# A change to a kernel

A Trainium2 kernel in Tile for eight cores. Each change is traced through the code before it is run; then its result is given, and at the end why.

## The inputs

From the reference program:

~~~python
kernel_name = 'mk_seq_postln_d1_jaxref_r4_92fd38'
_drawn_inputs = setup_float32
def setup_float32(seed: int=0):
    np.random.seed(seed)
    _w = jnp.asarray
    def _L0_attn_setup():
        import jax, jax.numpy as jnp
        import numpy as np
        EMBED_DIM = 256
        PROJ_DIM = 64
        key = jax.random.key(0)
        kx, kq, kk = jax.random.split(key, 3)
        x = jax.random.normal(kx, (8, 1024, EMBED_DIM), dtype=jnp.float32)
        scale = 1.0 / PROJ_DIM ** 0.5
        q_proj = jax.random.normal(kq, (EMBED_DIM, PROJ_DIM), dtype=jnp.float32) * scale
        k_proj = jax.random.normal(kk, (EMBED_DIM, PROJ_DIM), dtype=jnp.float32) * scale
        return {'x': x, 'q_proj': q_proj, 'k_proj': k_proj}
    _L0_attn_in = _L0_attn_setup()
    def _L0_ffn_setup():
        import jax, jax.numpy as jnp
        import numpy as np
        B, S, D, H, E, F, K = (2, 256, 256, 16, 8, 1024, 2)
        EPS = 1e-05
        def _layernorm(x, g, b):
            mu = jnp.mean(x, axis=-1, keepdims=True)
            var = jnp.mean(jnp.square(x - mu), axis=-1, keepdims=True)
            return (x - mu) * jax.lax.rsqrt(var + EPS) * g + b
        key = jax.random.key(0)
        ks = jax.random.split(key, 12)
        w = lambda k, shape: jax.random.normal(k, shape, dtype=jnp.float32) * 0.02
        return {'x': jax.random.normal(ks[0], (B, S, D), dtype=jnp.float32), 'ln1_g': jnp.ones((D,), jnp.float32), 'ln1_b': jnp.zeros((D,), jnp.float32), 'ln2_g': jnp.ones((D,), jnp.float32), 'ln2_b': jnp.zeros((D,), jnp.float32), 'Wq': w(ks[1], (D, D)), 'Wk': w(ks[2], (D, D)), 'Wv': w(ks[3], (D, D)), 'Wo': w(ks[4], (D, D)), 'Wg': w(ks[5], (D, E)), 'W1': w(ks[6], (E, D, F)), 'b1': jnp.zeros((E, F), jnp.float32), 'W2': w(ks[7], (E, F, D)), 'b2': jnp.zeros((E, D), jnp.float32)}
    _L0_ffn_in = _L0_ffn_setup()
    _d = {'L0_attn_x': _L0_attn_in['x'], 'L0_attn_q_proj': _L0_attn_in['q_proj'], 'L0_attn_k_proj': _L0_attn_in['k_proj'], 'L0_ffn_ln1_g': _L0_ffn_in['ln1_g'], 'L0_ffn_ln1_b': _L0_ffn_in['ln1_b'], 'L0_ffn_ln2_g': _L0_ffn_in['ln2_g'], 'L0_ffn_ln2_b': _L0_ffn_in['ln2_b'], 'L0_ffn_Wq': _L0_ffn_in['Wq'], 'L0_ffn_Wk': _L0_ffn_in['Wk'], 'L0_ffn_Wv': _L0_ffn_in['Wv'], 'L0_ffn_Wo': _L0_ffn_in['Wo'], 'L0_ffn_Wg': _L0_ffn_in['Wg'], 'L0_ffn_W1': _L0_ffn_in['W1'], 'L0_ffn_b1': _L0_ffn_in['b1'], 'L0_ffn_W2': _L0_ffn_in['W2'], 'L0_ffn_b2': _L0_ffn_in['b2']}
    _x0 = _d['L0_attn_x']
    _d['L0_attn_x'] = jax.random.normal(jax.random.fold_in(jax.random.key(0), 1), (1, 4096, 256), dtype=_x0.dtype)
    del _x0
    return _d
def setup_float32(seed=0):
    import zlib
    import numpy as np
    out = dict(_drawn_inputs(seed))
    spreads = {'L0_ffn_ln1_g': (1.0, 0.6),
     'L0_ffn_ln1_b': (0.0, 0.8),
     'L0_ffn_ln2_g': (1.0, 0.6),
     'L0_ffn_ln2_b': (0.0, 0.409),
     'L0_ffn_b1': (0.0, 0.618),
     'L0_ffn_b2': (0.0, 0.1)}
    factors = {'L0_ffn_Wq': 8.0, 'L0_ffn_Wk': 8.0}
    for name, (base, spread) in spreads.items():
        noise = np.random.default_rng([zlib.crc32(name.encode()), seed]).standard_normal(out[name].shape)
        drawn = base * np.exp(spread * noise) if base else spread * noise
        out[name] = jnp.asarray(drawn.astype(out[name].dtype))
    for name, factor in factors.items():
        out[name] = (out[name] * factor).astype(out[name].dtype)
    return out
def setup_inputs():
    return {k: jnp.asarray(v).astype(jnp.bfloat16) for k, v in setup_float32(0).items()}
~~~

## The kernel

This version passes the check below. Lines that stand in the diff are not repeated here, as marked.

~~~python
import concourse.bass as bass
import concourse.tile as tile
from concourse import mybir
from concourse.masks import make_identity
BF = mybir.dt.bfloat16
F32 = mybir.dt.float32
U32 = mybir.dt.uint32
ACT = mybir.ActivationFunctionType
ALU = mybir.AluOpType
AX = mybir.AxisListType
GROUPS = [list(range(8))]
EPS = 1e-5
NB = 4
NE = 8
def input_shard_spec():
    return {"L0_attn_x": (None, ("core_a", "core_b", "hbm"), None)}
def kernel(tc, ins, outs):
    nc = tc.nc
    out = outs[0]
    x = ins["L0_attn_x"]
    from contextlib import ExitStack
    with ExitStack() as es:
        const = es.enter_context(tc.sbuf_pool(name="const", bufs=1))
        work = es.enter_context(tc.sbuf_pool(name="work", bufs=2))
        one = es.enter_context(tc.sbuf_pool(name="one", bufs=1))
        pro_cm = tc.sbuf_pool(name="pro", bufs=1)
        pro = pro_cm.__enter__()
        psc = es.enter_context(tc.psum_pool(name="psc", bufs=2))
        pacc = es.enter_context(tc.psum_pool(name="pacc", bufs=1))
        pms = es.enter_context(tc.psum_pool(name="pms", bufs=1))
        nc.scalar.preload_act_table_set("natural_log_exp_and_others")
        def score_tile(shape, dt=F32):
# ... lines 33 to 70 stand in the diff
        nc.vector.memset(tinyb[:], 1e-18)
        epsb = const.tile([128, 1], F32, name="epsb")
        nc.vector.memset(epsb[:], EPS)
        kpad = const.tile([128, 2, 2, 4, 4, 32], BF, name="kpad")
# ... lines 75 to 81 stand in the diff
            for t in range(4):
                nc.tensor.transpose(pt[:, c, t, :], xs[:, t, c * 128 : c * 128 + 128], ident[:])
        nc.vector.tensor_copy(xT[:, 0], pt[:, 0])
        nc.scalar.copy(xT[:, 1], pt[:, 1])
        pk = score_tile([128, 4, 64])
        for t in range(4):
            for c in range(2):
                nc.tensor.matmul(pk[:, t, :], lhsT=xT[:, c, t, :], rhs=wqk[:, 0, c, :], start=c == 0, stop=c == 1)
        kp = pro.tile([128, 4, 64], BF, name="kp")
        nc.scalar.activation(kp[:], pk[:], ACT.Exp)
        pkv = misc_tile([64, 256])
        for t in range(4):
            nc.tensor.matmul(pkv[:], lhsT=kp[:, t, :], rhs=xs[:, t, :], start=t == 0, stop=t == 3)
        kvp = pro.tile([64, 256], BF, name="kvp")
        nc.vector.tensor_copy(kvp[:], pkv[:])
        kva = pro.tile([64, 8, 256], BF, name="kva")
        with tc.collective(replica_groups=GROUPS, shared_outs=[kva[:]], sems=1) as cc:
            cc.remote_dma_broadcast_einops(kva[:], kvp[:], remote_sem=cc.sems[0], repeat="R p f -> S p R f")
            cc.wait_inc(cc.sems[0], 16, acquire=[kva[:]])
        pq = score_tile([64, 512])
        for c in range(2):
            nc.tensor.matmul(pq[:], lhsT=wqk[:, 1, c, :], rhs=xT[:, c].rearrange("p t k -> p (t k)"), start=c == 0, stop=c == 1)
        qp = pro.tile([64, 512], BF, name="qp")
        nc.scalar.activation(qp[:], pq[:], ACT.Exp)
        for n in range(2):
            nc.vector.tensor_copy(
                kpad[:, n, :, :, :, 0:16], wraw[:, n].rearrange("p c (g j e) -> p c g j e", g=4, j=4)
            )
        vecs = const.tile([128, 72], F32, name="vecs")
        pv = misc_tile([128, 72], BF)
        nc.tensor.transpose(pv[:], rows[:], ident[0:72, 0:72])
        nc.vector.tensor_copy(vecs[:], pv[:])
        b1v = vecs[:, 0:64]
        pcm = misc_tile([128, 4])
        nc.tensor.matmul(pcm[:, 0:1], lhsT=bones[:].rearrange("p a b -> p (a b)"), rhs=onesc[:], start=True, stop=True)
        cm = const.tile([128, 1], F32, name="cm")
        nc.vector.tensor_scalar(cm[:], pcm[:, 0:1], 1.0 / 32, None, op0=ALU.mult)
        ncm = const.tile([128, 1], F32, name="ncm")
        nc.vector.tensor_scalar(ncm[:], pcm[:, 0:1], -1.0 / 32, None, op0=ALU.mult)
        pks = misc_tile([64, 256])
        for r in range(8):
            nc.tensor.matmul(pks[:], lhsT=ident[0:64, 0:64], rhs=kva[:, r, :], start=r == 0, stop=r == 7)
        kvs = pro.tile([64, 257], BF, name="kvs")
        nc.vector.memset(kvs[:, 256:257], 1.0)
        nc.vector.tensor_copy(kvs[:, 0:256], pks[:])
        y = const.tile([128, 4, 256], F32, name="y")
        mv = const.tile([128, 4, 2], F32, name="mv")
        for t in range(4):
            pn = score_tile([128, 257])
            nc.tensor.matmul(pn[:], lhsT=qp[:, t * 128 : t * 128 + 128], rhs=kvs[:], start=True, stop=True)
            zr = work.tile([128, 1], F32, name="zr")
            nc.vector.tensor_scalar(zr[:], pn[:, 256:257], 1e-8, None, op0=ALU.add)
            nc.vector.reciprocal(zr[:], zr[:])
            nc.vector.scalar_tensor_tensor(y[:, t, :], pn[:, 0:256], zr[:], xs[:, t, :], op0=ALU.mult, op1=ALU.add)
            st = work.tile([128, 6], F32, name="st")
            nc.vector.bn_stats(st[:], y[:, t, :])
            nc.vector.bn_aggr(mv[:, t, :], st[:])
        def rstd(dst, var):
            nc.scalar.activation(dst, var, ACT.Ln, bias=epsb[:])
            nc.scalar.activation(dst, dst, ACT.Exp, scale=-0.5)
        r1 = const.tile([128, 4], F32, name="r1")
        rstd(r1[:], mv[:, :, 1])
        v2 = const.tile([128, 4], F32, name="v2")
        nc.vector.tensor_tensor(v2[:], r1[:], r1[:], op=ALU.mult)
        nc.vector.tensor_tensor(v2[:], v2[:], mv[:, :, 1], op=ALU.mult)
        r2 = const.tile([128, 4], F32, name="r2")
        rstd(r2[:], v2[:])
        nc.vector.tensor_tensor(r2[:], r2[:], r1[:], op=ALU.mult)
        hx = pro.tile([128, 4, 256], BF, name="hx")
        x1 = y
        ph = score_tile([128, 2, 4, 128], BF)
        hT = const.tile([128, 2, 512], BF, name="hT")
        for t in range(4):
            nc.vector.tensor_scalar(hx[:, t, :], y[:, t, :], mv[:, t, 0:1], r2[:, t : t + 1], op0=ALU.subtract, op1=ALU.mult)
            for c in range(2):
                nc.tensor.transpose(ph[:, c, t, :], hx[:, t, c * 128 : c * 128 + 128], ident[:])
        for c in range(2):
            nc.vector.tensor_scalar(
                hT[:, c, :], ph[:, c].rearrange("p t k -> p (t k)"), vecs[:, 64 + c : 65 + c], vecs[:, 66 + c : 67 + c], op0=ALU.mult, op1=ALU.add
            )
        hall = const.tile([128, 8, 2, 512], BF, name="hall")
        with tc.collective(replica_groups=GROUPS, shared_outs=[hall[:]], sems=1) as cc:
            cc.remote_dma_broadcast_einops(hall[:], hT[:], remote_sem=cc.sems[0], repeat="R p c f -> S p R c f")
            cc.wait_inc(cc.sems[0], 16, acquire=[hall[:]])
        for t in range(4):
            nc.vector.tensor_scalar(x1[:, t, :], y[:, t, :], mv[:, t, 0:1], r1[:, t : t + 1], op0=ALU.subtract, op1=ALU.mult)
        KT = const.tile([128, 4, 4096], BF, name="KT")
# ... lines 169 to 185 stand in the diff
                for u in range(2):
                    t = 2 * t2 + u
                    for c in range(2):
                        nc.tensor.matmul(p[:, u, :], lhsT=src(c, t * 128, 128), rhs=wv[:, c, :], start=c == 0, stop=c == 1)
                nc.vector.tensor_copy(
# ... lines 191 to 276 stand in the diff
            nc.vector.max_index(i8[:], m8[:], lg[:])
            fi = work.tile([128, 2], F32, name="fi")
# ... lines 279 to 284 stand in the diff
            nc.vector.tensor_scalar(wt[:, 0:1], e2[:], 1.0, None, op0=ALU.add)
            nc.vector.reciprocal(wt[:, 0:1], wt[:, 0:1])
            nc.vector.tensor_tensor(wt[:, 1:2], wt[:, 0:1], e2[:], op=ALU.mult)
            w8 = work.tile([128, 8], F32, name="w8")
            t8 = work.tile([128, 8], F32, name="t8")
            nc.vector.tensor_scalar(w8[:], iota8[:], fi[:, 0:1], wt[:, 0:1], op0=ALU.is_equal, op1=ALU.mult)
            nc.vector.tensor_scalar(t8[:], iota8[:], fi[:, 1:2], wt[:, 1:2], op0=ALU.is_equal, op1=ALU.mult)
# ... lines 292 to 337 stand in the diff
                k += 1
# ... lines 339 to 377 stand in the diff
        kvdone = [True] + [False] * 7
        def need_kv(s):
# ... lines 380 to 435 stand in the diff
            cc.wait_inc(cc.sems[0], 16, acquire=[every[:]])
        nc.sync.dma_start(out=out[0].rearrange("(r p t) d -> p r t d", r=8, t=4), in_=every[:].rearrange("p r c (u f) -> p r (c u) f", u=2))
~~~

## The check

Each version is built for the chip and then run in the instruction-level simulator with its race detector on. The run must end, and the outputs must be finite and agree with the reference within bounds. A version can fail by a data race, a semaphore race, a deadlock, NaN or inf, wrong values, a read of memory that it has not written, or a refusal by the build. The simulator fills memory that was never written with NaN and refuses most reads of bytes that still belong to an earlier tile. Tile gives a tile its slot at its first write; tiles of one tag take their slots in the order in which the code first writes them, while other ready work may be reordered; a deadlock over slots is found when the kernel is built.

## Change 1, to the kernel above

~~~diff
--- before.py
+++ after.py
@@ -33,38 +33,41 @@
             return psc.tile(shape, dt, name="score", tag="score", padded_shape=None) if False else psc.tile(shape, dt, name="score", tag="score")
         def misc_tile(shape, dt=F32):
             return pms.tile(shape, dt, name="misc", tag="misc")
+        ident = const.tile([128, 128], BF, name="ident")
+        make_identity(nc, ident[:])
         xs = pro.tile([128, 4, 256], BF, name="xs")
         nc.sync.dma_start(out=xs[:], in_=x[0, :, :].rearrange("(p t) d -> p t d", t=4))
         wqk = pro.tile([128, 2, 2, 64], BF, name="wqk")
         nc.sync.dma_start(out=wqk[:, 0], in_=ins["L0_attn_k_proj"][:, :].rearrange("(c p) e -> p c e", p=128))
         nc.sync.dma_start(out=wqk[:, 1], in_=ins["L0_attn_q_proj"][:, :].rearrange("(c p) e -> p c e", p=128))
         wraw = pro.tile([128, 2, 2, 256], BF, name="wraw")
-        nc.gpsimd.dma_start(out=wraw[:, 0], in_=ins["L0_ffn_Wq"][:, :].rearrange("(c p) e -> p c e", p=128))
-        nc.gpsimd.dma_start(out=wraw[:, 1], in_=ins["L0_ffn_Wk"][:, :].rearrange("(c p) e -> p c e", p=128))
+        nc.scalar.dma_start(out=wraw[:, 0], in_=ins["L0_ffn_Wq"][:, :].rearrange("(c p) e -> p c e", p=128))
+        nc.scalar.dma_start(out=wraw[:, 1], in_=ins["L0_ffn_Wk"][:, :].rearrange("(c p) e -> p c e", p=128))
         rows = pro.tile([72, 128], BF, name="rows")
         nc.sync.dma_start(out=rows[0:64, :], in_=ins["L0_ffn_b1"][:, :].rearrange("e (c p) -> (e c) p", p=128))
         for n, nm in enumerate(["ln1_g", "ln1_b", "ln2_g", "ln2_b"]):
             nc.sync.dma_start(out=rows[64 + 2 * n : 66 + 2 * n, :], in_=ins["L0_ffn_" + nm][:].rearrange("(c p) -> c p", p=128))
         wv = const.tile([128, 2, 256], BF, name="wv")
         nc.sync.dma_start(out=wv[:], in_=ins["L0_ffn_Wv"][:, :].rearrange("(c p) e -> p c e", p=128))
-        wo = const.tile([128, 2, 256], BF, name="wo")
-        nc.sync.dma_start(out=wo[:], in_=ins["L0_ffn_Wo"][:, :].rearrange("(c p) e -> p c e", p=128))
+        wo = const.tile([128, 4, 256], BF, name="wo")
+        nc.gpsimd.memset(wo[:], 0.0)
+        for j in range(4):
+            nc.sync.dma_start(
+                out=wo[32 * j : 32 * j + 16, :, :], in_=ins["L0_ffn_Wo"][:, :].rearrange("(g j e) d -> j e g d", g=4, j=4)[j]
+            )
         wg = const.tile([128, 2, 8], BF, name="wg")
         nc.sync.dma_start(out=wg[:], in_=ins["L0_ffn_Wg"][:, :].rearrange("(c p) e -> p c e", p=128))
         b2 = const.tile([8, 256], BF, name="b2")
         nc.sync.dma_start(out=b2[:], in_=ins["L0_ffn_b2"][:, :])
         w1 = const.tile([128, 8, 2, 1024], BF, name="w1")
         w2 = const.tile([128, 8, 8, 256], BF, name="w2")
-        for e in range(NE):
-            nc.sync.dma_start(out=w1[:, e], in_=ins["L0_ffn_W1"][e].rearrange("(c p) f -> p c f", p=128))
-        for e in range(NE):
-            nc.sync.dma_start(out=w2[:, e], in_=ins["L0_ffn_W2"][e].rearrange("(c p) d -> p c d", p=128))
-        ident = const.tile([128, 128], BF, name="ident")
-        make_identity(nc, ident[:])
         bones = const.tile([128, 4, 32], BF, name="bones")
         nc.vector.memset(bones[:], 0.0)
         for j in range(4):
             nc.vector.memset(bones[32 * j : 32 * j + 32, j, 16:17], 1.0)
+        sel = const.tile([128, 4, 32], BF, name="sel")
+        for j in range(4):
+            nc.vector.tensor_copy(sel[:, j, :], ident[:, 32 * j + 16 : 32 * j + 17].to_broadcast([128, 32]))
         onesc = const.tile([128, 1], BF, name="onesc")
         nc.vector.memset(onesc[:], 1.0)
         tinyb = const.tile([128, 1], F32, name="tinyb")
@@ -75,7 +78,7 @@
         nc.vector.memset(kpad[:], 0.0)
         iota8 = const.tile([128, 8], F32, name="iota8")
         for e in range(NE):
-            nc.gpsimd.memset(iota8[:, e : e + 1], float(e))
+            nc.vector.memset(iota8[:, e : e + 1], float(e))
         xT = pro.tile([128, 2, 4, 128], BF, name="xT")
         pt = score_tile([128, 2, 4, 128], BF)
         for c in range(2):
@@ -169,17 +172,16 @@
         V = const.tile([128, 32, 16, 17], BF, name="V")
         nc.gpsimd.memset(V[:, :, :, 16:17], 1.0)
         QT = const.tile([128, 4, 512], BF, name="QT")
-        ssq = const.tile([128, 4], F32, name="ssq")
-        def k_proj(s, src):
-            for g in range(4):
-                p = misc_tile([128, 512])
-                for c in range(2):
-                    nc.tensor.matmul(p[:], lhsT=kpad[:, 1, c, g].rearrange("p j e -> p (j e)"), rhs=src(c, 0, 512), start=c == 0, stop=c == 1)
-                nc.vector.tensor_scalar(KT[:, g, s * 512 : s * 512 + 512], p[:], cm[:], None, op0=ALU.add)
-                if s == 0:
-                    scr = one.tile([128, 512], BF, name="scr")
-                    nc.scalar.activation(scr[:], p[:], ACT.Square, accum_out=ssq[:, g : g + 1])
-                yield
+        bones2 = bones[:].rearrange("p a b -> p (a b)")
+        sel2 = sel[:].rearrange("p a b -> p (a b)")
+        pid = nc.tensor.partition_id()
+        def own(c, o, n):
+            return hT[:, c, o : o + n]
+        def k_one(s, src, g):
+            p = misc_tile([128, 512])
+            for c in range(2):
+                nc.tensor.matmul(p[:], lhsT=kpad[:, 1, c, g].rearrange("p j e -> p (j e)"), rhs=src(c, 0, 512), start=c == 0, stop=c == 1)
+            nc.vector.tensor_scalar(KT[:, g, s * 512 : s * 512 + 512], p[:], cm[:], None, op0=ALU.add)
         def v_proj(s, src):
             for t2 in range(2):
                 p = misc_tile([128, 2, 256])
@@ -191,86 +193,122 @@
                     V[:, s * 4 + 2 * t2 : s * 4 + 2 * t2 + 2, :, 0:16], p[:].rearrange("p u (h e) -> p u h e", h=16)
                 )
                 yield
-        def own(c, o, n):
-            return hT[:, c, o : o + n]
-        for _ in k_proj(0, own):
-            pass
-        ssqb = const.tile([128, 4], BF, name="ssqb")
-        nc.vector.tensor_copy(ssqb[:], ssq[:])
-        pkap = misc_tile([128, 4])
-        bones2 = bones[:].rearrange("p a b -> p (a b)")
-        nc.tensor.matmul(pkap[:], lhsT=bones2, rhs=ssqb[:], start=True, stop=True)
-        kap = const.tile([128, 4], F32, name="kap")
-        nc.vector.tensor_scalar(kap[:], pkap[:], 2.75 * 2.75 / 8192.0, None, op0=ALU.mult)
-        for g in range(4):
-            p = score_tile([128, 512])
-            for c in range(2):
-                nc.tensor.matmul(p[:], lhsT=kpad[:, 0, c, g].rearrange("p j e -> p (j e)"), rhs=hT[:, c, :], start=c == 0, stop=c == 1)
-            sq = work.tile([128, 512], BF, name="sq")
-            nc.scalar.activation(sq[:], p[:], ACT.Square)
-            p2 = misc_tile([128, 512])
-            nc.tensor.matmul(p2[:], lhsT=bones2, rhs=sq[:], start=True, stop=True)
-            nq = one.tile([128, 512], F32, name="nq")
-            nc.scalar.activation(nq[:], p2[:], ACT.Ln, bias=tinyb[:], scale=kap[:, g : g + 1])
-            nc.scalar.activation(nq[:], nq[:], ACT.Exp, scale=0.5)
-            nc.vector.scalar_tensor_tensor(QT[:, g, :], nq[:], ncm[:], p[:], op0=ALU.mult, op1=ALU.add)
-        for _ in v_proj(0, own):
-            pass
-        pid = nc.tensor.partition_id()
         def kv_other(s):
             slot = (pid + s) & 7
             def src(c, o, n):
                 return hall[:, bass.ds(slot, 1), c, o : o + n].rearrange("p a f -> p (a f)")
-            yield from k_proj(s, src)
+            for g in range(4):
+                k_one(s, src, g)
+                yield
             yield from v_proj(s, src)
+        def qk_own(g):
+            k_one(0, own, g)
+            p = score_tile([128, 512])
+            for c in range(2):
+                nc.tensor.matmul(p[:], lhsT=kpad[:, 0, c, g].rearrange("p j e -> p (j e)"), rhs=hT[:, c, :], start=c == 0, stop=c == 1)
+            nc.vector.tensor_copy(QT[:, g, :], p[:])
+            yield
+            scr = one.tile([128, 512], BF, name="scr")
+            ssq = work.tile([128, 1], F32, name="ssq")
+            nc.scalar.activation(scr[:], KT[:, g, 0:512], ACT.Square, accum_out=ssq[:])
+            ssqb = work.tile([128, 1], BF, name="ssqb")
+            nc.vector.tensor_copy(ssqb[:], ssq[:])
+            sq = one.tile([128, 512], BF, name="sq")
+            nc.vector.tensor_tensor(sq[:], QT[:, g, :], QT[:, g, :], op=ALU.mult)
+            yield
+            pkap = misc_tile([128, 1])
+            nc.tensor.matmul(pkap[:], lhsT=bones2, rhs=ssqb[:], start=True, stop=True)
+            kap = work.tile([128, 1], F32, name="kap")
+            nc.vector.tensor_scalar(kap[:], pkap[:], 2.75 * 2.75 / 8192.0, None, op0=ALU.mult)
+            p2 = misc_tile([128, 512])
+            nc.tensor.matmul(p2[:], lhsT=bones2, rhs=sq[:], start=True, stop=True)
+            nq = one.tile([128, 512], F32, name="nq")
+            nc.scalar.activation(nq[:], p2[:], ACT.Ln, bias=tinyb[:], scale=kap[:])
+            nc.scalar.activation(nq[:], nq[:], ACT.Exp, scale=0.5)
+            nc.vector.scalar_tensor_tensor(QT[:, g, :], nq[:], ncm[:], QT[:, g, :], op0=ALU.mult, op1=ALU.add)
+            yield
+        nc.vector.tensor_copy(w1[0:1, :, 0, 0], hall[0:1, :, 0, 0])
+        nc.vector.tensor_copy(w2[0:1, :, 0, 0], hall[0:1, :, 0, 0])
+        for e in range(NE):
+            nc.sync.dma_start(out=w1[:, e], in_=ins["L0_ffn_W1"][e].rearrange("(c p) f -> p c f", p=128))
+        for e in range(NE):
+            nc.sync.dma_start(out=w2[:, e], in_=ins["L0_ffn_W2"][e].rearrange("(c p) d -> p c d", p=128))
         pro_cm.__exit__(None, None, None)
         ptp = es.enter_context(tc.sbuf_pool(name="ptp", bufs=4, reuse_waits="tile"))
-        part = const.tile([128, 4, 272], F32, name="part")
+        part = const.tile([128, 4, 512], F32, name="part")
         fin = const.tile([128, 4, 256], BF, name="fin")
         xx = const.tile([128, 4, 256], F32, name="xx")
-        def layer_norm(dst, src, tag):
+        acc = pacc.tile([128, 512], F32, name="acc", tag="acc")
+        nc.vector.memset(acc[:], 0.0)
+        state = {}
+        tail = [False]
+        spare = []
+        def bank(shape, dt=F32):
+            if not tail[0]:
+                return misc_tile(shape, dt)[:]
+            if not spare:
+                big = score_tile([128, 1536])
+                spare.extend([big[:, i * 512 : i * 512 + 512] for i in range(3)])
+            ap = spare.pop(0)
+            n = 1
+            for d in shape[1:]:
+                n *= d
+            ap = ap[0 : shape[0]]
+            if dt == BF:
+                ap = ap.bitcast(BF)
+            ap = ap[:, 0:n]
+            if len(shape) == 3:
+                ap = ap.rearrange("p (a b) -> p a b", a=shape[1])
+            return ap
+        def ln_stats(src):
             st = work.tile([128, 6], F32, name="st")
             nc.vector.bn_stats(st[:], src)
             m2 = work.tile([128, 2], F32, name="m2")
             nc.vector.bn_aggr(m2[:], st[:])
+            return m2
+        def ln_apply(dst, src, m2):
             rr = work.tile([128, 1], F32, name="rr")
             rstd(rr[:], m2[:, 1:2])
             nc.vector.tensor_scalar(dst, src, m2[:, 0:1], rr[:], op0=ALU.subtract, op1=ALU.mult)
-        state = {}
+        hp_ = {}
         def moe_a(b):
             ctx = state[b]
-            rl = work.tile([128, 16], F32, name="rl")
-            nc.vector.reciprocal(rl[:], ctx[:, :, 16])
-            cb = work.tile([128, 16, 16], BF, name="cb")
-            nc.vector.tensor_tensor(cb[:], ctx[:, :, 0:16], rl[:].unsqueeze(2).to_broadcast([128, 16, 16]), op=ALU.mult)
-            cbf = cb[:].rearrange("p h e -> p (h e)")
-            pT = misc_tile([128, 2, 128], BF)
-            for c in range(2):
-                nc.tensor.transpose(pT[:, c, :], cbf[:, c * 128 : c * 128 + 128], ident[:])
-            cT = work.tile([128, 2, 128], BF, name="cT")
-            nc.vector.tensor_copy(cT[:], pT[:])
-            yield
-            po = misc_tile([128, 256])
-            for c in range(2):
-                nc.tensor.matmul(po[:], lhsT=cT[:, c, :], rhs=wo[:, c, :], start=c == 0, stop=c == 1)
+            lb = work.tile([128, 512], BF, name="lb")
+            nc.vector.tensor_copy(lb[:], ctx[:])
+            yield
+            pl = bank([128, 512])
+            nc.tensor.matmul(pl, lhsT=sel2, rhs=lb[:], start=True, stop=True)
+            rl = one.tile([128, 512], F32, name="rl")
+            nc.vector.reciprocal(rl[:], pl)
+            cT = work.tile([128, 512], BF, name="cT")
+            nc.vector.tensor_tensor(cT[:], ctx[:], rl[:], op=ALU.mult)
+            yield
+            if not tail[0]:
+                yield
+            po = bank([128, 256])
+            for g in range(4):
+                nc.tensor.matmul(po, lhsT=cT[:, g * 128 : g * 128 + 128], rhs=wo[:, g, :], start=g == 0, stop=g == 3)
             x2 = work.tile([128, 256], F32, name="x2")
-            nc.vector.tensor_tensor(x2[:], po[:], x1[:, b, :], op=ALU.add)
+            nc.vector.tensor_tensor(x2[:], po, x1[:, b, :], op=ALU.add)
+            m2 = ln_stats(x2[:])
+            if not tail[0]:
+                yield
+            mh = work.tile([128, 256], BF, name="mh")
+            ln_apply(mh[:], x2[:], m2)
             nc.vector.tensor_tensor(xx[:, b, :], x2[:], x1[:, b, :], op=ALU.add)
-            mh = work.tile([128, 256], BF, name="mh")
-            layer_norm(mh[:], x2[:], "m")
-            yield
-            pT = misc_tile([128, 2, 128], BF)
+            yield
+            pT = bank([128, 2, 128], BF)
             for c in range(2):
                 nc.tensor.transpose(pT[:, c, :], mh[:, c * 128 : c * 128 + 128], ident[:])
             mT = work.tile([128, 2, 128], BF, name="mT")
             for c in range(2):
                 nc.vector.tensor_scalar(mT[:, c, :], pT[:, c, :], vecs[:, 68 + c : 69 + c], vecs[:, 70 + c : 71 + c], op0=ALU.mult, op1=ALU.add)
             yield
-            pr = misc_tile([128, 8])
-            for c in range(2):
-                nc.tensor.matmul(pr[:], lhsT=mT[:, c, :], rhs=wg[:, c, :], start=c == 0, stop=c == 1)
+            pr = bank([128, 8])
+            for c in range(2):
+                nc.tensor.matmul(pr, lhsT=mT[:, c, :], rhs=wg[:, c, :], start=c == 0, stop=c == 1)
             lg = work.tile([128, 8], F32, name="lg")
-            nc.vector.tensor_copy(lg[:], pr[:])
+            nc.vector.tensor_copy(lg[:], pr)
             m8 = work.tile([128, 8], F32, name="m8")
             nc.vector.max(m8[:], lg[:])
             i8 = work.tile([128, 8], U32, name="i8")
@@ -279,6 +317,22 @@
             nc.vector.tensor_copy(fi[:], i8[:, 0:2])
             d2 = work.tile([128, 1], F32, name="d2")
             nc.vector.tensor_tensor(d2[:], m8[:, 1:2], m8[:, 0:1], op=ALU.subtract)
+            hp = one.tile([128, 64, 128], BF, name="hp")
+            def up(o):
+                pu = bank([128, 4, 128])
+                for u in range(4):
+                    e, fc = divmod(o + u, 8)
+                    for c in range(2):
+                        nc.tensor.matmul(pu[:, u, :], lhsT=w1[:, e, c, fc * 128 : fc * 128 + 128], rhs=mT[:, c, :], start=c == 0, stop=c == 1)
+                nc.vector.tensor_tensor(
+                    hp[:, o : o + 4, :], pu, b1v[:, o : o + 4].unsqueeze(2).to_broadcast([128, 4, 128]), op=ALU.add
+                )
+            if not tail[0]:
+                yield
+            up(0)
+            yield
+            up(4)
+            yield
             e2 = work.tile([128, 1], F32, name="e2")
             nc.scalar.activation(e2[:], d2[:], ACT.Exp)
             wt = work.tile([128, 2], F32, name="wt")
@@ -292,46 +346,41 @@
             nc.vector.tensor_tensor(w8[:], w8[:], t8[:], op=ALU.add)
             w8b = work.tile([128, 8], BF, name="w8b")
             nc.vector.tensor_copy(w8b[:], w8[:])
-            hp = one.tile([128, 8, 8, 128], BF, name="hp")
-            yield
-            pw = misc_tile([8, 128], BF)
-            nc.tensor.transpose(pw[:], w8b[:], ident[:])
+            for o in range(8, 64, 4):
+                up(o)
+                yield
+            pw = bank([8, 128], BF)
+            nc.tensor.transpose(pw, w8b[:], ident[:])
             wT = work.tile([8, 128], BF, name="wT")
-            nc.vector.tensor_copy(wT[:], pw[:])
+            nc.vector.tensor_copy(wT[:], pw)
             state[b] = (w8, wT, hp)
             yield
-            for e in range(NE):
-                for half in range(2):
-                    pu = misc_tile([128, 4, 128])
-                    for u in range(4):
-                        fc = half * 4 + u
-                        for c in range(2):
-                            nc.tensor.matmul(pu[:, u, :], lhsT=w1[:, e, c, fc * 128 : fc * 128 + 128], rhs=mT[:, c, :], start=c == 0, stop=c == 1)
-                    o = e * 8 + half * 4
-                    nc.vector.tensor_tensor(
-                        hp[:, e, half * 4 : half * 4 + 4, :], pu[:], b1v[:, o : o + 4].unsqueeze(2).to_broadcast([128, 4, 128]), op=ALU.add
-                    )
-                    yield
         def moe_gelu(b):
             w8, wT, hp = state[b]
             for q in range(4):
-                sl = hp[:, 2 * q : 2 * q + 2].rearrange("p e f t -> p (e f t)")
+                sl = hp[:, 16 * q : 16 * q + 16].rearrange("p f t -> p (f t)")
                 nc.scalar.activation(sl, sl, ACT.Gelu_apprx_tanh)
             nc.scalar.preload_act_table_set("natural_log_exp_and_others")
         def moe_b(b):
             w8, wT, hp = state[b]
-            pd = misc_tile([128, 256])
-            nc.tensor.matmul(pd[:], lhsT=wT[:], rhs=b2[:], start=True, stop=True)
+            pd = bank([128, 256])
+            nc.tensor.matmul(pd, lhsT=wT[:], rhs=b2[:], start=True, stop=True)
             mo = work.tile([128, 256], F32, name="mo")
-            nc.vector.tensor_tensor(mo[:], pd[:], xx[:, b, :], op=ALU.add)
+            nc.vector.tensor_tensor(mo[:], pd, xx[:, b, :], op=ALU.add)
             yield
             for e in range(NE):
-                pd = misc_tile([128, 256])
+                pd = bank([128, 256])
                 for fc in range(8):
-                    nc.tensor.matmul(pd[:], lhsT=hp[:, e, fc, :], rhs=w2[:, e, fc, :], start=fc == 0, stop=fc == 7)
-                nc.vector.scalar_tensor_tensor(mo[:], pd[:], w8[:, e : e + 1], mo[:], op0=ALU.mult, op1=ALU.add)
-                yield
-            layer_norm(fin[:, b, :], mo[:], "f")
+                    nc.tensor.matmul(pd, lhsT=hp[:, e * 8 + fc, :], rhs=w2[:, e, fc, :], start=fc == 0, stop=fc == 7)
+                    if fc == 3:
+                        yield
+                nc.vector.scalar_tensor_tensor(mo[:], pd, w8[:, e : e + 1], mo[:], op0=ALU.mult, op1=ALU.add)
+                yield
+            m2 = ln_stats(mo[:])
+            if not tail[0]:
+                yield
+            ln_apply(fin[:, b, :], mo[:], m2)
+            yield
         def run(gen, n=None):
             k = 0
             for _ in gen:
@@ -339,39 +388,15 @@
                 if n is not None and k >= n:
                     return False
             return True
-        units = []
+        chunks = []
+        for g in range(4):
+            us = [(kt, j) for kt in range(4) for j in range(4)]
+            chunks += [(0, g, us[i : i + 3], i == 0, i + 3 >= len(us)) for i in range(0, len(us), 3)]
+        c1 = len(chunks)
         for b in range(NB):
-            units += [(0, b, kt, j) for kt in range(4) for j in range(4)]
-        for b in range(NB):
-            units += [(1, b, kt, j) for kt in range(4, 32) for j in range(4)]
-        chunks = [units[i : i + 3] for i in range(0, len(units), 3)]
-        accs = {}
+            us = [(kt, j) for kt in range(4, 32) for j in range(4)]
+            chunks += [(1, b, us[i : i + 3], i == 0, i + 3 >= len(us)) for i in range(0, len(us), 3)]
         pend = []
-        def emit_av(ch, PT):
-            for i, (ph_, b, kt, j) in enumerate(ch):
-                key = (ph_, b)
-                first = key not in accs
-                if first:
-                    accs[key] = pacc.tile([128, 512], F32, name="acc", tag="acc")
-                acc = accs[key]
-                for g in range(4):
-                    hd = 4 * g + j
-                    nc.tensor.matmul(
-                        acc[:, hd * 17 : hd * 17 + 17],
-                        lhsT=PT[:, i * 512 + g * 128 : i * 512 + g * 128 + 128],
-                        rhs=V[:, kt, hd, :],
-                        start=first and g == 0,
-                        stop=False,
-                        skip_group_check=True,
-                    )
-                if j == 3 and kt == (3 if ph_ == 0 else 31):
-                    if ph_ == 0:
-                        nc.vector.tensor_copy(part[:, b, :], acc[:, 0:272])
-                    else:
-                        ctx = work.tile([128, 16, 17], F32, name="ctx")
-                        nc.vector.tensor_tensor(ctx[:].rearrange("p h e -> p (h e)"), acc[:, 0:272], part[:, b, :], op=ALU.add)
-                        state[b] = ctx
-                        done.append(b)
         done = []
         filler = []
         kvgen = [None] + [kv_other(s) for s in range(1, 8)]
@@ -380,56 +405,123 @@
             if not kvdone[s]:
                 run(kvgen[s])
                 kvdone[s] = True
-        nchunks = len(chunks)
-        c1 = next(i for i, ch in enumerate(chunks) if ch[-1][0] == 1)
-        for ci, ch in enumerate(chunks):
-            for (ph_, b, kt, j) in ch:
-                need_kv(kt // 4)
-            ps = score_tile([128, 1536])
-            for g in range(4):
-                for i, (ph_, b, kt, j) in enumerate(ch):
-                    nc.tensor.matmul(
-                        ps[:, i * 512 + g * 128 : i * 512 + g * 128 + 128],
-                        lhsT=KT[32 * j : 32 * j + 32, g, kt * 128 : kt * 128 + 128],
-                        rhs=QT[32 * j : 32 * j + 32, g, b * 128 : b * 128 + 128],
-                        start=True,
-                        stop=True,
-                        tile_position=(32 * j, 0),
+        started = set()
+        def emit_av(ch, PT):
+            ph_, b, us, _, last = ch
+            def av(i, kt, j, hd, o, n):
+                key = (ph_, b, j)
+                nc.tensor.matmul(
+                    acc[32 * j : 32 * j + 17, o : o + n],
+                    lhsT=V[:, kt, hd, :],
+                    rhs=PT[:, i * 512 + o : i * 512 + o + n],
+                    start=key not in started,
+                    stop=False,
+                    skip_group_check=True,
+                    tile_position=(0, 32 * j),
+                )
+                started.add(key)
+            if ph_ == 0:
+                for i, (kt, j) in enumerate(us):
+                    av(i, kt, j, 4 * b + j, 0, 512)
+                if last:
+                    nc.vector.tensor_copy(part[:, b, :], acc[:])
+            else:
+                for g in range(4):
+                    for i, (kt, j) in enumerate(us):
+                        av(i, kt, j, 4 * g + j, g * 128, 128)
+                if last:
+                    ctx = work.tile([128, 512], F32, name="ctx")
+                    nc.vector.tensor_tensor(
+                        ctx[:].rearrange("p (g q) -> p g q", g=4),
+                        acc[:].rearrange("p (g q) -> p g q", g=4),
+                        part[:, :, b * 128 : b * 128 + 128],
+                        op=ALU.add,
                     )
-            n = 512 * len(ch)
-            PT = ptp.tile([128, 1536], BF, name="PT")
-            nc.scalar.activation(PT[:, 0:n], ps[:, 0:n], ACT.Exp, scale=0.25)
-            pend.append((ch, PT))
-            if len(pend) > 2:
+                    state[b] = ctx
+                    done.append(b)
+        with tc.manual_schedule(engines={mybir.EngineType.PE, mybir.EngineType.Activation}):
+            run(qk_own(0))
+            vgen = v_proj(0, own)
+            qkq = [vgen, qk_own(1), qk_own(2), qk_own(3)]
+            burst = 0
+            for ci, ch in enumerate(chunks):
+                ph_, b, us, _, _ = ch
+                if ph_ == 1:
+                    for (kt, j) in us:
+                        need_kv(kt // 4)
+                elif b > 0:
+                    while len(qkq) > 3 - b + 0:
+                        run(qkq.pop(0))
+                ps = score_tile([128, 1536])
+                if ph_ == 0:
+                    for i, (kt, j) in enumerate(us):
+                        nc.tensor.matmul(
+                            ps[:, i * 512 : i * 512 + 512],
+                            lhsT=KT[32 * j : 32 * j + 32, b, kt * 128 : kt * 128 + 128],
+                            rhs=QT[32 * j : 32 * j + 32, b, :],
+                            start=True,
+                            stop=True,
+                            tile_position=(32 * j, 0),
+                        )
+                else:
+                    for g in range(4):
+                        for i, (kt, j) in enumerate(us):
+                            nc.tensor.matmul(
+                                ps[:, i * 512 + g * 128 : i * 512 + g * 128 + 128],
+                                lhsT=KT[32 * j : 32 * j + 32, g, kt * 128 : kt * 128 + 128],
+                                rhs=QT[32 * j : 32 * j + 32, g, b * 128 : b * 128 + 128],
+                                start=True,
+                                stop=True,
+                                tile_position=(32 * j, 0),
+                            )
+                n = 512 * len(us)
+                PT = ptp.tile([128, 1536], BF, name="PT")
+                nc.scalar.activation(PT[:, 0:n], ps[:, 0:n], ACT.Exp, scale=0.25)
+                pend.append((ch, PT))
+                if ci == 0:
+                    run(qkq.pop(0))
+                elif qkq and ci >= 1:
+                    if run(qkq[0], 1):
+                        qkq.pop(0)
+                if len(pend) > 2:
+                    emit_av(*pend.pop(0))
+                if ci >= c1 - 3:
+                    for s in range(1, 8):
+                        if not kvdone[s]:
+                            kvdone[s] = run(kvgen[s], 2 if ci < c1 + 4 else 1)
+                            break
+                while done:
+                    b = done.pop(0)
+                    filler.append(("g", moe_a(b)))
+                    filler.append(("f", b))
+                    filler.append(("g", moe_b(b)))
+                budget = 1
+                while filler and budget > 0:
+                    kind, g_ = filler[0]
+                    if kind == "f":
+                        moe_gelu(g_)
+                        filler.pop(0)
+                        burst = 3
+                        break
+                    if burst:
+                        budget += 2
+                        burst -= 1
+                    if run(g_, 1):
+                        filler.pop(0)
+                    budget -= 1
+            while pend:
                 emit_av(*pend.pop(0))
-            if ci >= c1 - 2:
-                for s in range(1, 8):
-                    if not kvdone[s]:
-                        kvdone[s] = run(kvgen[s], 3)
-                        break
+            for kind, g_ in filler:
+                if kind == "f":
+                    moe_gelu(g_)
+                else:
+                    run(g_)
+            tail[0] = True
             while done:
                 b = done.pop(0)
-                filler.append(("g", moe_a(b)))
-                filler.append(("f", b))
-                filler.append(("g", moe_b(b)))
-            if filler:
-                kind, g_ = filler[0]
-                if kind == "f":
-                    moe_gelu(g_)
-                    filler.pop(0)
-                else:
-                    if run(g_, 1):
-                        filler.pop(0)
-        while pend:
-            emit_av(*pend.pop(0))
-        while done:
-            b = done.pop(0)
-            filler += [("g", moe_a(b)), ("f", b), ("g", moe_b(b))]
-        for kind, g_ in filler:
-            if kind == "f":
-                moe_gelu(g_)
-            else:
-                run(g_)
+                run(moe_a(b))
+                moe_gelu(b)
+                run(moe_b(b))
         every = hall
         with tc.collective(replica_groups=GROUPS, shared_outs=[every[:]], sems=1) as cc:
             cc.remote_dma_broadcast_einops(every[:], fin[:].rearrange("p (c u) f -> p c (u f)", c=2), remote_sem=cc.sems[0], repeat="R p c f -> S p R c f")
~~~

### Trace

1. The diff, in order.
 - `ident` moves up. `wraw` loads move to `nc.scalar`.
 - `wo` becomes [128,4,256], zeroed, then filled by four DMAs. The `w1`/`w2` loads move down. `sel` is new. `iota8` memsets go to VectorE.
 - `k_proj` splits into `k_one`. `qk_own(g)` replaces the own-block code (tags scr, sq, nq in `one`; ssq, ssqb, kap in `work`).
 - Two VectorE copies from `hall` into `w1`/`w2` precede their DMAs.
 - `part` becomes [128,4,512]. `acc` is one PSUM tile with a memset. `bank()` yields a misc tile, or in the tail a third of a score tile.
 - `moe_a`/`moe_b` use a transposed context and more yields; `hp` is [128,64,128].
 - Chunks are split per group or block. `emit_av` writes 17 partitions per quadrant. PE and Activation run under `manual_schedule`.

2. Loads. `ident` is built before `sel` reads `ident[:, 32 * j + 16 : ...]`. Does the `wo` memset leave rows right? The DMA for j writes partitions 32j..32j+15 from "(g j e) d -> j e g d", so row 32j+e, column g is Wo row 64g+16j+e. That is head 4g+j, as `kpad` lays heads out. Rows 16..31 of each quadrant stay 0, and Tile orders the overlapping writes. This closes.

3. `w1[0:1, :, 0, 0]` is [1,8], as is `hall[0:1, :, 0, 0]`. The later DMAs overwrite all of `w1[:, e]` and `w2[:, e]` and depend on the copies, so no placeholder value survives. `hall` is read after `acquire=[hall[:]]`.

4. The shift. `bones2` has ones only in columns 32j+16, so `cm` is 1 at those rows and 0 elsewhere. ssq is now taken from KT, which holds the added 1 at row 16: does 512 extra terms break kappa? The sum of k² covers 8192 elements. With weights of spread 0.16 and a normalised input of 256 widened features, k is around 4 and the sum above 10^5, so 512 adds under one percent. The shift depends on the query only and cancels in the division. In `nq`, other rows compute Ln(1e-18), which is finite, and `ncm` is 0 there. The QT update has the same pattern in and out. Values hold.

5. Generator order. `run(qk_own(0))` precedes everything. At ci=0 `vgen` runs fully and `qkq` has 3 entries. By b=1 the one step per chunk has brought it to 2, by b=2 to 1, by b=3 to 0. So group b's KT and QT are emitted before its scores. The first `emit_av` is at ci=2, after V.

6. Score banks. Phase 0 writes `i * 512 .. +512` floats, one 2 KiB bank per i, by one row tile j. The three units of a chunk have different banks. Phase 1 places four 128-wide pieces in bank i, again from one j. Different row tiles never meet in one bank within a chunk, and the next use waits for Exp.

7. `acc`. Output `acc[32j:32j+17]`, position (0,32j), K=128, M=17. Column tiles may share a bank, as the Trainium skill's PSUM page states for different column tiles. Phase 0, g=0: chunk 0 has (0,0),(0,1),(0,2), each with start; chunk 1 begins with (0,3) with start, then (1,0) without. The last chunk holds only (3,3). Phase 1: first (4,0) at g=0 starts and clears the quadrant's bits over the bank; g=1..3 find clear bits and overwrite; later kt add. Each j starts once per block, before any other write to its quadrant in that block. The copy to `part` is read before the next start by a tracked dependency.

8. Does `part`/`ctx` read unwritten PSUM? The memset covers all 128×512; rows 17..31 of each quadrant are never named by a matmul and stay 0. `sel2` then copies row 32j+16, the denominator, to its 32 rows, so `rl` is finite. The slice `part[:, :, b*128:...]` is [p,g,q], matching acc's g*128+q.

9. Misc slot, one buffer. In `moe_b` a yield after fc==3 leaves `pd` half accumulated. Could another misc tile come between, giving a deadlock? In the main loop that would be `kvgen` or `qkq`. `moe_b(0)` starts after block 0 of phase 1, whose kt reach 31, so `need_kv` has finished s=1..7; `qkq` is empty. Fillers run one generator at a time. No request can intervene.

10. `work`, two buffers. Chunks per block: 112/3 gives 38. moe_a is about 25 steps, gelu 1, moe_b 20, seven of them in the burst, about 40 chunks. ctx(2) is written about 76 chunks after ctx(0), long after `cT` of block 0. ctx(3) follows moe_a(1)'s reads. `hp` with one slot is reused only after `moe_b` of the preceding block. PT: at most 3 pending of 4.

11. Tail. `big` is three banks; psc 2×3, pms 1, pacc 1 make 8. Each slice is consumed before the tile two later is written. The bf16 view is 1024 wide and cut to n, [128,2,128] and [8,128].

12. SBUF bytes per partition. const: w1, w2, KT 98304; V 17408; hall 16384; part 8192; y, QT, xx, kpad 16384; wo, hT, fin 6144; the rest 2944: 165760. work 2×7968 = 15936. one 22528. ptp 12288; pro 15648. Peak 219872, or 216512 with ptp. The Trainium skill gives 229376 active and about 212992 after the software descriptor scratch. If that scratch is always reserved, the total is over by some KiB. The diff removes the only two printed `gpsimd.dma_start` calls, the users of that ring; whether the reserve goes with them the code does not show. This stays open and is the one real threat.

13. Weighing. No certain race, stale read or wrong index was found; the riskiest new access is the full read of `acc`, closed by `nc.vector.memset(acc[:], 0.0)`. A refusal for space is possible, resting on an approximate figure. The forecast is a pass, with the space total as the main doubt.

Verdict before the run: it passes the check (chance of passing: 62 in 100).

### Result

The version was refused by the build.

~~~text
ValueError: Not enough space for pool "pro" with 15.28125 kb per partition, max_allocated=0 in MemoryType.SB. There was 8.40625 kb per partition left
Pool allocated at kernel.py:33
~~~

## Trying a fix

Step 12 found it: "pro" is its 15648 bytes, 15.28125 KiB, against 8.40625 KiB (8608 bytes) left, so 7040 bytes are missing; `ptp` would lack 3680. Dropping `xx` frees 4096; sharing `nq` with `rl`, and `x2` with `mo`, frees 2048 each: 8192.

~~~diff
--- before.py
+++ after.py
@@ -223,5 +223,5 @@
             p2 = misc_tile([128, 512])
             nc.tensor.matmul(p2[:], lhsT=bones2, rhs=sq[:], start=True, stop=True)
-            nq = one.tile([128, 512], F32, name="nq")
+            nq = one.tile([128, 512], F32, name="nq", tag="nq")
             nc.scalar.activation(nq[:], p2[:], ACT.Ln, bias=tinyb[:], scale=kap[:])
             nc.scalar.activation(nq[:], nq[:], ACT.Exp, scale=0.5)
@@ -238,5 +238,4 @@
         part = const.tile([128, 4, 512], F32, name="part")
         fin = const.tile([128, 4, 256], BF, name="fin")
-        xx = const.tile([128, 4, 256], F32, name="xx")
         acc = pacc.tile([128, 512], F32, name="acc", tag="acc")
         nc.vector.memset(acc[:], 0.0)
@@ -279,5 +278,5 @@
             pl = bank([128, 512])
             nc.tensor.matmul(pl, lhsT=sel2, rhs=lb[:], start=True, stop=True)
-            rl = one.tile([128, 512], F32, name="rl")
+            rl = one.tile([128, 512], F32, name="rl", tag="nq")
             nc.vector.reciprocal(rl[:], pl)
             cT = work.tile([128, 512], BF, name="cT")
@@ -289,5 +288,5 @@
             for g in range(4):
                 nc.tensor.matmul(po, lhsT=cT[:, g * 128 : g * 128 + 128], rhs=wo[:, g, :], start=g == 0, stop=g == 3)
-            x2 = work.tile([128, 256], F32, name="x2")
+            x2 = work.tile([128, 256], F32, name="x2", tag="x2")
             nc.vector.tensor_tensor(x2[:], po, x1[:, b, :], op=ALU.add)
             m2 = ln_stats(x2[:])
@@ -296,5 +295,5 @@
             mh = work.tile([128, 256], BF, name="mh")
             ln_apply(mh[:], x2[:], m2)
-            nc.vector.tensor_tensor(xx[:, b, :], x2[:], x1[:, b, :], op=ALU.add)
+            nc.vector.tensor_tensor(x1[:, b, :], x2[:], x1[:, b, :], op=ALU.add)
             yield
             pT = bank([128, 2, 128], BF)
@@ -366,6 +365,6 @@
             pd = bank([128, 256])
             nc.tensor.matmul(pd, lhsT=wT[:], rhs=b2[:], start=True, stop=True)
-            mo = work.tile([128, 256], F32, name="mo")
-            nc.vector.tensor_tensor(mo[:], pd, xx[:, b, :], op=ALU.add)
+            mo = work.tile([128, 256], F32, name="mo", tag="x2")
+            nc.vector.tensor_tensor(mo[:], pd, x1[:, b, :], op=ALU.add)
             yield
             for e in range(NE):
~~~

The room left becomes 8608 + 8192 = 16800 bytes, against 15648 for `pro` and later 12288 for `ptp`. `x1` of a block has no later reader than the `mo` sum, so the in-place add keeps values. All `nq` uses precede `rl`, and the blocks' `x2` and `mo` follow one another, so no slot cycle arises. The margin is 1152 bytes; a fault in the unrun quadrant matmuls or in `bank` may still be hidden. Chance of passing: 73 in 100.

The patched version passed the check.

The run confirms that the patched version fits the room and keeps the values within bounds; it was not run on a chip, and no edit was tested alone. The patch cures the fault for the check by freeing bytes. It gives up the separate `xx` and some buffer slack between `x2` and `mo`, but no part of the change. Giving `scr` and `sq` one tag would free 1024 bytes more.

## Why change 1 failed

The pools open together must fit in the partition at once. The rule is the build's; the Trainium skill's SBUF page gives its origin, 224 KiB active less 16 KiB of descriptor scratch. Before the change the printed tiles of `const`, `work` and `one` came to 194144 bytes, and `pro` brought that to 209792. The change adds 10080, most through `part`, `lb`, `rl` and `ctx`.

On a chip. The build refuses this version, so no program exists and nothing reaches a chip.

The trace in hindsight. Step 12 went wrong in its conclusion rather than its sums; its figure of 212992 comes within 160 bytes of the ceiling that the message implies. It wrote "If that scratch is always reserved, the total is over by some KiB" and left it open, supposing that removing the only two printed `gpsimd.dma_start` calls might return the reserve. The SBUF page subtracts the scratch without such a condition, and no printed line releases it. Against 212992 the step's own peak was 6880 over, so the refusal should have ranked as the finding. Summing the earlier kernel as well would have shown a passing version 3200 bytes under that figure, with 10080 then added.

Step 13 called the figure approximate and forecast a pass, although the overshoot far exceeded the doubt in it. The total with `ptp` was over too, so shrinking `pro` alone would not have been enough.

To carry over. When a change widens tiles or adds tags in any pool, count each tag at its largest tile times its own number of buffers, total every pool that is open together and hold the sum against the usable SBUF after the descriptor scratch, whether or not the kernel still issues DMAs from GpSimd.
